# A change to a kernel

A Trainium2 kernel in raw Bass. Each change is traced through the code before it is run; then its result is given, and at the end why.

## The inputs

From the reference program:

~~~python
kernel_name = 'mk_cond_seq_d1_seqx_r4_e9ce3f'
~~~

The reference program's inputs, by name, type and shape:

~~~text
x: float32 [2, 1024, 288]
cond_1152: float32 [2, 288]
L0_cond_w_adaln: float32 [288, 1728]
L0_cond_b_adaln: float32 [1728]
L0_cond_w_qkv: float32 [288, 864]
L0_cond_b_qkv: float32 [864]
L0_cond_w_proj: float32 [288, 288]
L0_cond_b_proj: float32 [288]
L0_cond_w_gate: float32 [288, 4]
L0_cond_w1: float32 [4, 288, 1152]
L0_cond_b1: float32 [4, 1152]
L0_cond_w2: float32 [4, 1152, 288]
L0_cond_b2: float32 [4, 288]
~~~

## The kernel

This version passes the check below. Parts that the changes do not touch are left out, as marked.

~~~python
import math
from contextlib import ExitStack
import concourse.bass as bass
from concourse import mybir
ALU = mybir.AluOpType
ACT = mybir.ActivationFunctionType
AX = mybir.AxisListType
F32 = mybir.dt.float32
F32R = mybir.dt.float32r
F16 = mybir.dt.float16
I32 = mybir.dt.int32
U32 = mybir.dt.uint32
P = 128
B, N, C = 2, 1024, 288
T = B * N
NT = T // P
NH, HD = 16, 18
HP = 32
HA = HD + 1
GH = 4
NG = NH // GH
GG = B * NG
GC = GH * HD
HALF = N // 2
KT = N // P
QT = HALF // P
# ... lines 27 to 37 left out
BIAS_AT = 3 * HP
REM = C - 2 * P
LN_EPS = 1e-6
SCALE = HD ** -0.5
SH_MSA, SC_MSA = 0, C
G_MSA, SH_MLP, SC_MLP = 0, C, 2 * C
PRODUCTS = [(0, 0, 0, 0), (0, 1, 0, 1), (0, 2, 0, 2), (0, 0, 1, 0), (0, 1, 1, 1), (1, 0, 0, 0), (1, 1, 0, 1)]
def f32(ap):
    return ap.bitcast(F32)
def split_weights(eng, hi, lo, raw, done):
# ... lines 48 to 51 left out
    for i, q in enumerate((1, 3)):
        s = slice(q * HP, q * HP + REM)
# ... lines 54 to 56 left out
def load_rows(eng, dst, w, sem):
    eng.dma_start(dst[:, 0:2], w[0:2 * P].rearrange("(k p) n -> p k n", p=P)).then_inc(sem, 16)
    for q in range(4):
        eng.dma_start(dst[q * HP:q * HP + REM, 2], w[2 * P:C]).then_inc(sem, 16)
LOADS = 5
def rounds(*stages, extra=None):
    for r in range(min(0, *(d for d, _ in stages)), NT + max(d for d, _ in stages)):
# ... lines 64 to 68 left out
def build_kernel(nc, x, cond, w_adaln, b_adaln, w_qkv, b_qkv, w_proj, b_proj, w_gate, w1, b1, w2, b2, out):
    outer = ExitStack()
    def sb(stack, name, shape, dt=F32):
        return stack.enter_context(nc.sbuf_tensor(name, shape, dt))
    def far(stack, name, shape, dt=F32):
        return stack.enter_context(nc.sbuf_tensor(name, shape, dt, side="right"))
    def pb(stack, name, shape, dt=F32):
        return stack.enter_context(nc.psum_tensor(name, shape, dt))
    def sem(stack, name):
        return stack.enter_context(nc.semaphore(name))
    o_dram = nc.dram_tensor("o_scratch", (B, 2, P, QT, C), F32, kind="Internal").ap()
# ... lines 80 to 82 left out
    with outer:
# ... lines 84 to 92 left out
        xn_dram = nc.dram_tensor("xn_scratch", (P, NT, WIDE_ROW), F32, kind="Internal").ap()
# ... lines 94 to 99 left out
        with before_experts:
# ... lines 101 to 103 left out
            with setup_and_attention:
                v_aug = sb(setup_and_attention, "v_aug", [P, NT, NH, HA])
                wqk = (sb(setup_and_attention, "wqk_raw", [P, 3, 2, GC]),
                       sb(setup_and_attention, "wqk_hi", [P, 3, 2, GH, HP], F32R),
                       sb(setup_and_attention, "wqk_lo", [P, 2, 2, GH, HP], F32R),
                       sb(setup_and_attention, "bqk", [P, GG, 2]),
                       sem(setup_and_attention, "w_ld"), sem(setup_and_attention, "w_split"),
                       sem(setup_and_attention, "bias_ld"))
                heads = HeadParts(nc, sb, sem, setup_and_attention, x_hi, x_lo, wqk)
                late.stage_in(heads.parts)
                setup(nc, sb, pb, sem, xt, cond, w_adaln, b_adaln, w_qkv, b_qkv, x_hi, x_lo, mod_late, g_mlp, ident,
                      half_neg, v_aug, wqk, heads, outputs_in.tiles)
                late.projection_weights(far, before_experts)
                attention(nc, sb, pb, sem, w_qkv, ident, v_aug, wqk, heads, o_dram, late, outputs_in, mod_late)
# ... lines 118 to 120 left out
class OutputTiles:
# ... lines 122 to 127 left out
    def load(self, sp, t):
        b, half, qt = t // KT, (t % KT) // QT, t % QT
# ... lines 130 to 137 left out
class LateWeights:
# ... lines 139 to 141 left out
    def __init__(self, nc, sem, outer, w_proj, b_proj, w_gate, w1, b1, w2, b2):
# ... lines 143 to 146 left out
        self.tails = nc.dram_tensor("w1_tails", (NE, P, H), F32, kind="Internal").ap()
# ... lines 148 to 161 left out
    def projection_weights(self, far, stack):
        self.wp_hi = [far(stack, f"wp_hi{b}", [P, 3, C], F32R) for b in range(B)]
        self.wp_lo = [far(stack, f"wp_lo{b}", [P, 2, C], F32R) for b in range(B)]
        self.wg = far(stack, "wg", [P, 3, HP])
        self.bp_raw = far(stack, "bp_raw", [2 * HP, C])
        self.bp_g = far(stack, "bp_g", [2 * HP, B, C])
        self.bp = far(stack, "bp", [2 * HP, B, C], F32R)
        self.ones = far(stack, "ones", [2 * HP, P], F32R)
    def add_place(self, flat):
        self.places.append((split_tiles(flat, 3, 2, H, 0), split_tiles(flat, HT, HT, C, 5 * H)))
    def tail_buffers(self, sb, stack):
# ... lines 173 to 175 left out
        self.eb_raw = sb(stack, "eb_raw", [NE * HT, P + HP])
        self.eb_hi = sb(stack, "eb_hi", [NE * HT, P + HP], F32R)
        self.eb_lo = sb(stack, "eb_lo", [NE * HT, P + HP])
    def stage_in(self, parts):
        words = f32(parts[:].rearrange("p a b n -> p (a b n)"))
# ... lines 181 to 186 left out
    def load_tails(self, eng):
        last = self.w1[:, 2 * P:C].rearrange("e r n -> r e n")
        for q in (0, 2, 3):
            eng.dma_start(self.tails[:, q * HP:(q + 1) * HP].rearrange("e r n -> r e n"), last).then_inc(self.tail_ld, 16)
        eng.dma_start(self.eb_raw[:, 0:P], self.b1.rearrange("e (a n) -> (e a) n", n=P)).then_inc(self.eb_ld, 16)
        eng.dma_start(self.eb_raw[:, P:P + HP], self.b2.rearrange("e (a n) -> (e a) n", n=HP)).then_inc(self.eb_ld, 16)
# ... lines 193 to 197 left out
    def store_expert_biases(self, eng):
        eng.wait_ge(self.tail_ld, 48)
        eng.wait_ge(self.eb_ok, 2)
        for e in range(NE):
            s = slice(e * HT, (e + 1) * HT)
            for i, part in enumerate((f32(self.eb_hi[s]), self.eb_lo[s])):
                eng.dma_start(self.tails[e, BIAS_AT + i].rearrange("(a n) -> a n", n=P), part[:, 0:P])\
                   .then_inc(self.tail_st, 16)
                eng.dma_start(self.tails[e, BIAS_AT + 2 + i, 0:C].rearrange("(a n) -> a n", n=HP), part[:, P:P + HP])\
                   .then_inc(self.tail_st, 16)
    def load_tail_chunk(self, eng, i):
        c = slice(i * C, (i + 1) * C)
# ... lines 210 to 220 left out
    def store_tail_chunk(self, eng, i):
        c = slice(i * C, (i + 1) * C)
        eng.wait_ge(self.tl_ok, 2 * (i + 1))
        for e in range(NE):
            eng.dma_start(self.tails[e, HP:2 * HP, c], self.tl_lo[e * REM:(e + 1) * REM]).then_inc(self.tail_st, 16)
    def load_projections(self, eng):
        eng.wait_ge(self.bp_zero, 2)
        for q in range(2):
            eng.dma_start(self.bp_raw[q * HP:q * HP + 1], self.b_proj.rearrange("(a n) -> a n", a=1))\
# ... lines 230 to 237 left out
    def split_projections(self, eng, gate):
        eng.memset(f32(self.ones[:]), 1.0).then_inc(self.bp_ok, 1)
        eng.wait_ge(self.bp_ld, 32)
        eng.tensor_tensor(self.bp_g[:], self.bp_raw[:].unsqueeze(1).broadcast_to([2 * HP, B, C]), gate[0:2 * HP],
# ... lines 242 to 245 left out
        eng.tensor_tensor(self.bp[HP:HP + 1], self.bp_g[HP:HP + 1], f32(self.bp[HP:HP + 1]), ALU.subtract)\
# ... lines 247 to 256 left out
    def load_piece(self, eng, e, i):
# ... lines 258 to 261 left out
        if i < 3:
            c = slice(i * self.PIECE, (i + 1) * self.PIECE)
# ... lines 264 to 268 left out
        else:
            r = slice((i - 3) * self.PIECE, (i - 2) * self.PIECE)
            eng.dma_start(buf[:, :, 0:C], self.w2[e, r].rearrange("(k p) n -> p k n", p=P))\
               .then_inc(self.piece_ld[i % 2], 16)
    def piece(self, e, i):
        (w1s, w2s), raw = self.places[e], self.raw(e, i)
        if i < 3:
            c = slice(i * self.PIECE, (i + 1) * self.PIECE)
            hi, lo = (w[:, :, c] for w in w1s)
        else:
            r = slice(3 * (i - 3), 3 * (i - 2))
# ... lines 280 to 284 left out
    def piece_high(self, act, e, i):
        raw, hi, _ = self.piece(e, i)
# ... lines 287 to 293 left out
    def split_piece(self, pool, e, i):
        raw, hi, _ = self.piece(e, i)
# ... lines 296 to 298 left out
def load_group_weights(sp, w_qkv, wqk_raw, w_ld, g):
# ... lines 300 to 303 left out
    for q in range(4):
        sp.dma_start(wqk_raw[q * HP:q * HP + REM, 2], w_qkv[2 * P:C, 0:2 * C]
                     .rearrange("p (a n) -> p a n", a=2)[:, :, c:c + GC]).then_inc(w_ld, 16)
def split_group_weights(eng, wqk, g):
    wqk_raw, wqk_hi, wqk_lo, _, w_ld, w_split, _ = wqk
    eng.wait_ge(w_ld, 16 * 6 * (g + 1))
    hi = wqk_hi[:, :, :, :, 0:HD].rearrange("p k a h d -> p (k a) h d")
    lo = wqk_lo[:, :, :, :, 0:HD].rearrange("p k a h d -> p (k a) h d")
    raw = wqk_raw[:].rearrange("p k a (h d) -> p (k a) h d", d=HD)
# ... lines 313 to 315 left out
    for i, q in enumerate((1, 3)):
        r = slice(q * HP, q * HP + REM)
# ... lines 318 to 320 left out
class HeadParts:
    Q_LO, Q_HI, K_HI, K_LO = range(4)
    BLOCK = 64
    MAX_ROW = 3 * HD
    STACKS = 3
    def __init__(self, nc, sb, sem, stack, x_hi, x_lo, wqk):
        self.nc, self.x, self.wqk = nc, (x_hi, x_lo), wqk
        self.parts = sb(stack, "parts", [P, 4, 2, HALF], F32R)
        self.proj_f = sb(stack, "proj_f", [P, 2, HALF])
        self.stacks = [sb(stack, f"stack{i}", [P, 2, 2, 2, HALF], F32R) for i in range(2)]
        self.proj_mm = sem(stack, "proj_mm")
        self.proj_ok = sem(stack, "proj_ok")
        self.parts_ok = sem(stack, "parts_ok")
        self.ones_ok = sem(stack, "stack_ones_ok")
        self.stack_ld = [sem(stack, f"stack_ld{h}") for h in range(GH)]
    def parts_count(self, g, u):
        return 4 if g == 0 else 4 + 8 * (g - 1) + 2 * (u + 1)
    def ones_rows(self, pool, i):
        for hh in range(2):
            s = slice(hh * self.BLOCK + HP, (hh + 1) * self.BLOCK)
            pool.memset(f32(self.stacks[i][s, :, 1]), 1.0).then_inc(self.ones_ok, 1)
            pool.wait_ge(self.ones_ok, 2 * i + hh + 1)
    def products(self, g, a, half, bank, some=slice(0, len(PRODUCTS))):
        nc, tok = self.nc, (g // NG) * N + half * HALF
        for i, (xs, xk, ws, wk) in list(enumerate(PRODUCTS))[some]:
            w = self.wqk[1 + ws][:, wk, a].rearrange("p h d -> p (h d)")
            mm = nc.tensor.matmul(bank, w, self.x[xs][:, xk, tok:tok + HALF], start=(i == 0), stop=(i == 6))
        return mm
    def multiply(self, g, u, bank):
        self.products(g, u % 2, u // 2, bank[:]).then_inc(self.proj_mm, 1)
    def high(self, act, g, u, bank):
        half, a = u // 2, u % 2
        act.wait_ge(self.proj_mm, 4 * g + u + 1)
        self.nc.scalar.activation(self.parts[:, (self.Q_HI, self.K_HI)[a], half], bank[:], ACT.Identity,
                                  bias=self.wqk[3][:, g, a:a + 1])
    def whole(self, act, g, u, bank):
        n, a = 4 * g + u, u % 2
        if n >= 2:
            act.wait_ge(self.parts_ok, n - 1)
        self.nc.scalar.activation(self.proj_f[:, u % 2], bank[:], ACT.Identity, bias=self.wqk[3][:, g, a:a + 1])\
            .then_inc(self.proj_ok, 1)
    def low(self, pool, g, u):
        half, a = u // 2, u % 2
# ... lines 364 to 378 stand in the diff
    ctx = ExitStack()
    KC, KN = 96, 3
    wqk_raw, wqk_hi, wqk_lo, bqk, w_ld, w_split, bias_ld = wqk
    with ctx:
        mod_early = sb(ctx, "mod_early", [P, B, 2 * C])
        x_in = sb(ctx, "x_in", [P, NT, C])
        cond_t = sb(ctx, "cond_t", [KC, KN, B])
        sig = sb(ctx, "sig", [KC, KN, B])
        silu = sb(ctx, "silu", [KC, KN, B])
        silu_b = sb(ctx, "silu_b", [KC + 1, KN, B, P])
        wa = sb(ctx, "wa", [KC + 1, KN, MOD])
        bv = sb(ctx, "bv", [P, C])
        wv_raw = sb(ctx, "wv_raw", [P, 3, C])
        wv_hi = sb(ctx, "wv_hi", [P, 3, C], F32R)
        wv_lo = sb(ctx, "wv_lo", [P, 2, C], F32R)
        stats = sb(ctx, "stats", [P, NT, 6])
        mv = sb(ctx, "mv", [P, NT, 2])
        veps = sb(ctx, "veps", [P, NT])
        rstd = sb(ctx, "rstd", [P, NT])
        shift = sb(ctx, "shift", [P, NT])
        xn = sb(ctx, "xn", [P, 2, C])
        xm = sb(ctx, "xm", [P, 2, C])
        mod_ps = [pb(ctx, f"mod_ps{i}", [P, 512]) for i in range(3)]
        t_ps = [pb(ctx, f"t_ps{i}", [P, 3, P]) for i in range(3)]
        v_ps = [pb(ctx, f"v_ps{i}", [P, 512]) for i in range(2)]
# ... lines 404 to 430 left out
        v_ok = sem(ctx, "v_ok")
        MOD_BLOCKS = [(b, j) for b in range(B) for j in (1, 0)] + [(b, j) for b in range(B) for j in range(2, 6)]
        EARLY = 2 * C
        UNITS_AT = (9, 11, 13, 15)
        block = ctx.enter_context(nc.Block())
        @block.sync
        def _(sp):
            for b in range(B):
                sp.dma_start(cond_t[:, :, b], cond[b].rearrange("(k p) -> p k", p=KC)).then_inc(cond_ld, 16)
            for part, cols in enumerate((slice(0, EARLY), slice(EARLY, MOD))):
                sp.dma_start(wa[0:KC, :, cols], w_adaln[:, cols].rearrange("(k p) n -> p k n", p=KC))\
                  .then_inc(wa_ld[part], 16)
                sp.dma_start(wa[KC:KC + 1, KN - 1, cols], b_adaln[cols].rearrange("(a n) -> a n", a=1))\
                  .then_inc(wa_ld[part], 16)
                if part == 0:
                    for i in range(0, NT, 4):
                        sp.dma_start(x_in[:, i:i + 4], xt[:, i:i + 4]).then_inc(x_ld[i // 4], 16)
            load_group_weights(sp, w_qkv, wqk_raw, w_ld, 0)
            sp.wait_ge(bias_zero, 2)
            for h in range(GH):
                for a in range(2):
                    for b in range(B):
                        sp.dma_start(bqk[h * HP:h * HP + HD, b * NG:(b + 1) * NG, a],
                                     b_qkv[a * C:(a + 1) * C].rearrange("(g h d) -> h d g", h=GH, d=HD)[h])\
# ... lines 455 to 461 stand in the diff
            nc.gpsimd.memset(half_neg[:], -0.5).then_inc(const_ok, 1)
            pool.wait_ge(const_ok, 2)
            nc.gpsimd.affine_select(out=ident[:], in_=ident[:], compare_op=ALU.not_equal, fill=1.0, base=0,
                                    pattern=[[-1, P]], channel_multiplier=1).then_inc(const_ok, 1)
            pool.wait_ge(wv_ld, 16 * LOADS)
            split_weights(pool, wv_hi[:], wv_lo[:], wv_raw[:], (wv_ok, 0))
            nc.gpsimd.memset(bqk[:, :, 0], 0.0).then_inc(bias_zero, 1)
            nc.gpsimd.memset(bqk[:, :, 1], 1.0).then_inc(bias_zero, 1)
            nc.gpsimd.memset(f32(wqk_hi[:]), 0.0).then_inc(bias_zero, 1)
            nc.gpsimd.memset(f32(wqk_lo[:]), 0.0).then_inc(bias_zero, 1)
            pool.wait_ge(bias_zero, 4)
            for i in range(2):
                heads.ones_rows(pool, i)
            def roots(b):
                s = slice(b * KT, (b + 1) * KT)
                pool.wait_ge(veps_ok, b + 1)
                nc.gpsimd.tensor_tensor(rstd[:, s], veps[:, s], half_neg[:, s], ALU.pow).then_inc(rstd_ok, 1)
            roots(0)
            def add_shift(t):
                pool.wait_ge(xm_ok, t + 1)
                if t >= 4:
                    pool.wait_ge(t_ok, t - 3)
                nc.gpsimd.tensor_tensor(h[:, t % 4, 0:C], xm[:, t % 2], mod_early[:, t // KT, SH_MSA:SH_MSA + C],
                                        ALU.add).then_inc(h_ok, 1)
            def first_group(r):
# ... lines 487 to 491 left out
                if r - 2 in UNITS_AT:
                    heads.low(pool, 0, UNITS_AT.index(r - 2))
            rounds((2, add_shift), extra=first_group)
        @block.scalar
        def _(act):
            load_rows(act, wv_raw, w_qkv[:, 2 * C:3 * C], wv_ld)
            act.dma_start(bv[:], b_qkv[2 * C:3 * C].rearrange("(a n) -> a n", a=1).broadcast_to([P, C]))\
               .then_inc(bv_ld, 16)
            act.wait_ge(cond_ld, 32)
            nc.scalar.activation(sig[:], cond_t[:], ACT.Exp, scale=-1.0).then_inc(exp_ok, 1)
            def normalise(t):
                act.wait_ge(shift_ok, 2 * (t // KT) + 2)
                if t >= 2:
                    act.wait_ge(xm_ok, t - 1)
                nc.scalar.activation(xn[:, t % 2], x_in[:, t], ACT.Identity, scale=rstd[:, t:t + 1],
                                     bias=shift[:, t:t + 1]).then_inc(xn_ok, 1)
            def remainder(t):
                act.wait_ge(h_ok, t + 1)
                rem = h[:, t % 4, 2 * P:C].unsqueeze(1).broadcast_to([P, 3, REM])
                nc.scalar.copy(h[:, t % 4, C:3 * P].rearrange("p (q c) -> p q c", q=3), rem).then_inc(rem_ok, 1)
            def high_part(t):
                act.wait_ge(t_ok, t + 1)
                nc.scalar.copy(x_hi[:, :, t * P:(t + 1) * P], t_ps[t % 3][:]).then_inc(hi_ok, 1)
            def first_group(r):
                if r - 1 in UNITS_AT:
                    u = UNITS_AT.index(r - 1)
                    if u == 0:
                        act.wait_ge(bias_ld, 16 * 16)
# ... lines 520 to 525 stand in the diff
            nc.vector.memset(v_aug[:, :, :, HD:HA], 1.0)
            dve.wait_ge(exp_ok, 1)
            nc.vector.tensor_scalar(sig[:], sig[:], 1.0, None, ALU.add).then_inc(silu_step, 1)
            dve.wait_ge(silu_step, 1)
            nc.vector.reciprocal(sig[:], sig[:]).then_inc(silu_step, 1)
            dve.wait_ge(silu_step, 2)
            nc.vector.tensor_tensor(silu[:], cond_t[:], sig[:], ALU.mult).then_inc(silu_step, 1)
            dve.wait_ge(silu_step, 3)
            for k in range(KN):
                nc.vector.tensor_copy(silu_b[0:KC, k], silu[:, k].unsqueeze(2).broadcast_to([KC, B, P]))\
                  .then_inc(silu_ok, 1)
            def tile_stats(t):
                dve.wait_ge(x_ld[t // 4], 16)
                nc.vector.bn_stats(stats[:, t], x_in[:, t]).then_inc(stat_ok, 1)
            def tile_moments(t):
                dve.wait_ge(stat_ok, t + 1)
                nc.vector.bn_aggr(mv[:, t], stats[:, t]).then_inc(mv_ok, 1)
            def variances(b):
                s = slice(b * KT, (b + 1) * KT)
                dve.wait_ge(mv_ok, (b + 1) * KT)
                nc.vector.tensor_scalar(veps[:, s], mv[:, s, 1], LN_EPS, None, ALU.add).then_inc(veps_ok, 1)
            def shifts(b):
                s = slice(b * KT, (b + 1) * KT)
                dve.wait_ge(rstd_ok, b + 1)
                nc.vector.tensor_tensor(shift[:, s], mv[:, s, 0], rstd[:, s], ALU.mult).then_inc(shift_ok, 1)
# ... lines 551 to 575 left out
            def low_parts(t):
                s = slice(t * P, (t + 1) * P)
                dve.wait_ge(hi_ok, t + 1)
                nc.vector.tensor_tensor(x_lo[:, :, s], t_ps[t % 3][:, 0:2], f32(x_hi[:, 0:2, s]), ALU.subtract)
                nc.vector.tensor_tensor(x_hi[2 * HP:P, 2, s], t_ps[t % 3][2 * HP:P, 2], f32(x_hi[2 * HP:P, 2, s]),
                                        ALU.subtract).then_inc(lo_ok, 1)
            def values(t):
                dve.wait_ge(v_mm, t + 1)
                nc.vector.tensor_tensor(v_aug[:, t, :, 0:HD], v_ps[t % 2][:, 0:C].rearrange("p (h d) -> p h d", d=HD),
                                        bv[:].rearrange("p (h d) -> p h d", d=HD), ALU.add).then_inc(v_ok, 1)
# ... lines 586 to 599 left out
        def _(pe):
            def modulation(i):
# ... lines 602 to 606 left out
                for k in range(KN):
                    rows = slice(0, KC + (k == KN - 1))
                    mm = nc.tensor.matmul(mod_ps[i % 3][:, 0:C], silu_b[rows, k, b], wa[rows, k, j * C:(j + 1) * C],
# ... lines 610 to 623 left out
            def values(t):
# ... lines 625 to 627 left out
                for i, (xs, xk, ws, wk) in enumerate(PRODUCTS):
# ... lines 629 to 631 left out
            def beside(r):
                if 2 * B + r < len(MOD_BLOCKS):
                    modulation(2 * B + r)
                if r in UNITS_AT:
# ... lines 636 to 639 left out
                    if u >= 2:
                        pe.wait_ge(heads.proj_ok, u - 1)
                    pe.wait_ge(lo_ok, QT * (u // 2 + 1))
                    heads.multiply(0, u, mod_ps[u % 2])
            rounds((11, values), (4, transposes), extra=beside)
STEPS = 2 * KT
PAIRS = GH // 2
BLOCKS = 2 * GH * QT
# ... lines 648 to 651 left out
PROJ_AT = (1, 4, 7, 10)
UNITS = len(PROJ_AT)
def score_item(g, st, h):
    before = sum(GH * STEPS + UNITS * (i + 2 < GG) for i in range(g))
    return UNITS + before + GH * st + h + sum(st > at for at in PROJ_AT if g + 2 < GG)
def proj_item(g, u):
    return u if g == 1 else score_item(g - 2, PROJ_AT[u], GH - 1) + 1
class MaxPlan:
    def __init__(self):
        self.lead, self.steps, self.last = [], [[] for _ in range(STEPS * GG)], []
        self.rows_at, self.out_at, self.count, self.block = {}, {}, 0, 0
        self.maxima(self.lead, BLOCKS)
        self.turn(self.lead, "rows", 0)
        self.maxima(self.lead, AHEAD)
        due = []
        for t, items in enumerate(self.steps):
# ... lines 668 to 670 left out
            for turn in due:
                self.turn(items, "rows", turn)
# ... lines 673 to 678 left out
        self.turn(self.last, "out", 2 * GG - 1)
    def maxima(self, items, upto):
        while self.block < min(upto, 2 * GG * BLOCKS):
            n = PAIR_BLOCKS
            if self.block + n > upto:
                break
            items.append((self.count, "max", self.block // BLOCKS, self.block % BLOCKS, n))
            self.block, self.count = self.block + n, self.count + 1
    def turn(self, items, kind, turn):
        (self.rows_at if kind == "rows" else self.out_at)[turn] = self.count
        items.append((self.count, kind, turn, 0, 0))
        self.count += 1
def attention(nc, sb, pb, sem, w_qkv, ident, v_aug, wqk, heads, o_dram, late, outputs_in, mod_late):
    ctx = ExitStack()
    with ctx:
        wqk_raw, _, _, _, w_ld, w_split, _ = wqk
        proj_mm, parts_ok, stack_ld = heads.proj_mm, heads.parts_ok, heads.stack_ld
        heads.stacks.append(sb(ctx, "stack2", [P, 2, 2, 2, HALF], F32R))
        stack = heads.stacks
        negmax = sb(ctx, "negmax", [P, 2, BLOCKS])
        rowmax = sb(ctx, "rowmax", [P, 2, GH * QT])
        rows_hi = sb(ctx, "rows_hi", [GH * QT, 2, P], F32R)
        rows_lo = sb(ctx, "rows_lo", [GH * QT, 2, P], F32R)
        probs = sb(ctx, "probs", [P, 2, GH, HALF])
# ... lines 703 to 709 stand in the diff
        o_ps = pb(ctx, "o_ps", [P, HALF])
        zero_ok = sem(ctx, "zero_ok")
        max_mm = sem(ctx, "max_mm")
        max_free = sem(ctx, "max_free")
# ... lines 714 to 720 stand in the diff
        o_evac = sem(ctx, "o_evac")
        rsum_ok = sem(ctx, "rsum_ok")
        out_st = outputs_in.stored
        plan = MaxPlan()
        def max_bank(n):
            return m_ps[n % 2][:, 0]
        block = ctx.enter_context(nc.Block())
        @block.sync
        def _(sp):
            def load_w(g):
                if g < GG:
                    sp.wait_ge(w_split, 4 * g)
                    load_group_weights(sp, w_qkv, wqk_raw, w_ld, g)
            def load_stack(g):
                if g >= heads.STACKS:
                    sp.wait_ge(slot_mm, score_item(g - heads.STACKS, STEPS - 1, GH - 1) + 1)
                heads.load_stack(sp, g)
# ... lines 738 to 751 stand in the diff
                c = (g % NG) * GC
                sp.dma_start(o_dram[g // NG, half, :, :, c:c + GC],
# ... lines 754 to 760 stand in the diff
                    store(g - 1, 1)
                load_rows_of_max(g, 1)
                if g == 1:
                    late.load_tails(sp)
                if g == 2:
                    late.store_expert_biases(sp)
                if 2 <= g < 2 + H // C:
                    late.store_tail_chunk(sp, g - 2)
                if 1 <= g < 1 + H // C:
                    late.load_tail_chunk(sp, g - 1)
                if g == GG - 2:
                    for h in range(GH):
                        sp.wait_ge(stack_ld[h], 48 * GG)
                    late.load_projections(sp)
                    for i in (0, 1):
                        late.load_piece(sp, 0, i)
                if g == GG - 1:
                    for i in (4, 5):
                        late.load_piece(sp, 0, i)
                store(g, 0)
                if g + 1 < GG:
                    load_rows_of_max(g + 1, 0)
                if g + 2 < GG:
                    load_stack(g + 2)
                if g == GG - 2:
                    for i in (2, 3):
                        late.load_piece(sp, 0, i)
            for half in range(2):
                sp.wait_ge(out_st[half], 16 * (GG - 1))
            for t in range(outputs_in.BUFS):
                outputs_in.load(sp, t)
            store(GG - 1, 1)
        @block.gpsimd
        def _(pool):
            def split_w(g):
                if g < GG:
                    if g == 1:
                        pool.wait_ge(proj_mm, 4)
                    else:
                        pool.wait_ge(slot_mm, proj_item(g - 1, UNITS - 1) + 1)
                    split_group_weights(pool, wqk, g)
            def parts(g, u):
                half, a = u // 2, u % 2
                hi, lo = ((heads.Q_HI, heads.Q_LO), (heads.K_HI, heads.K_LO))[a]
                pool.wait_ge(slot_free, S_BANKS + proj_item(g, u) + 1)
                if u == 0:
                    for h in range(GH):
                        pool.wait_ge(stack_ld[h], 48 * g)
                nc.gpsimd.tensor_copy(heads.parts[:, hi, half], heads.proj_f[:, u % 2]).then_inc(parts_ok, 1)
# ... lines 810 to 822 stand in the diff
                    late.split_tail_chunk(nc.gpsimd, g - 3)
            pool.wait_ge(slot_mm, proj_item(GG - 1, UNITS - 1) + 1)
            late.split_projections(nc.gpsimd, mod_late[:, :, G_MSA:G_MSA + C])
            for i in range(late.PIECES):
                late.split_piece(nc.gpsimd, 0, i)
        @block.scalar
        def _(act):
            act.sem_inc(slot_free, S_BANKS)
            def project(g, u):
                k = proj_item(g, u)
                act.wait_ge(slot_mm, k + 1)
                act.wait_ge(parts_ok, heads.parts_count(g, u) - 4)
                nc.scalar.activation(heads.proj_f[:, u % 2], s_ps[k % S_BANKS][:], ACT.Identity,
                                     bias=wqk[3][:, g, u % 2:u % 2 + 1]).then_inc(slot_free, 1)
            def exponential(g, st, h):
                k = score_item(g, st, h)
                act.wait_ge(slot_mm, k + 1)
                if h == 0:
                    act.wait_ge(pv_free, 16 * g + st + 1)
                nc.scalar.activation(probs[:, st % 2, h], s_ps[k % S_BANKS][:], ACT.Exp, scale=SCALE)\
                  .then_inc(slot_free, 1)
            def out_of_bank(turn):
                act.wait_ge(pv_free, 2 + KT * (turn + 1))
                if turn >= 2:
                    act.wait_ge(max_mm, plan.out_at[turn - 2] + 1)
# ... lines 848 to 853 stand in the diff
                        exponential(g, st, h)
                    if st == 0 and g >= 1:
                        out_of_bank(2 * g - 1)
                    if st == KT:
                        out_of_bank(2 * g)
                    if st in PROJ_AT and g + 2 < GG:
                        project(g + 2, PROJ_AT.index(st))
            out_of_bank(2 * GG - 1)
        @block.vector
        def _(dve):
            nc.vector.memset(o_ps[:], 0.0).then_inc(zero_ok, 1)
            dve.sem_inc(max_free, 2)
            def maxima(n, turn, first, count):
                half = turn % 2
                dve.wait_ge(max_mm, n + 1)
                nc.vector.tensor_reduce(negmax[:, half, first:first + count], m_ps[n % 2][:], AX.X, ALU.max, negate=True)\
                  .then_inc(max_free, 1)
                if first + count == BLOCKS:
                    dve.wait_ge(max_free, 2 + n + 1)
                    nc.vector.tensor_reduce(rowmax[:, half].rearrange("p (h b) -> p b h", h=2),
                                            negmax[:, half].rearrange("p (b k h) -> p b h k", k=2, h=2), AX.X, ALU.min)\
                      .then_inc(rowmax_ok, 1)
            def rows(n, turn):
                g, half = turn // 2, turn % 2
                bank = max_bank(n)
                dve.wait_ge(max_mm, n + 1)
                if g >= 1:
                    dve.wait_ge(rows_ld[half], 64 * g)
                nc.vector.tensor_copy(rows_hi[:, half], bank[0:GH * QT, 0:P]).then_inc(rows_step, 1)
                dve.wait_ge(rows_step, turn + 1)
                nc.vector.tensor_tensor(rows_lo[:, half], bank[0:GH * QT, 0:P], f32(rows_hi[:, half]),
                                        ALU.subtract).then_inc(max_free, 1)
            def normalise(n, turn):
                g, half = turn // 2, turn % 2
                o = max_bank(n).rearrange("p (t c) -> p t c", c=HP)
                dve.wait_ge(max_mm, n + 1)
                nc.vector.reciprocal(rsum[:, half], o[:, :, HD]).then_inc(rsum_ok, 1)
                dve.wait_ge(rsum_ok, turn + 1)
                if g >= 1:
                    dve.wait_ge(out_st[half], 16 * g)
                nc.vector.tensor_tensor(o_norm[:, half], o[:, :, 0:HD],
                                        rsum[:, half].unsqueeze(2).broadcast_to([P, QT * GH, HD]),
                                        ALU.mult).then_inc(max_free, 1)
            def item(n, kind, turn, first, count):
                if kind == "max":
                    maxima(n, turn, first, count)
                elif kind == "rows":
                    rows(n, turn)
                else:
                    normalise(n, turn)
            for items in (plan.lead, *plan.steps, plan.last):
                for it in items:
                    item(*it)
        @block.tensor
        def _(pe):
            pe.sem_inc(pv_free, 2)
            def project(g, u, some):
                k = proj_item(g, u)
                if some.start == 0:
                    if u == 0:
                        pe.wait_ge(w_split, 4 * (g + 1))
                    pe.wait_ge(slot_free, k + 1)
                mm = heads.products(g, u % 2, u // 2, s_ps[k % S_BANKS][:], some)
                if some.stop == len(PRODUCTS):
                    mm.then_inc(slot_mm, 1)
            def maxima(n, turn, first, count):
                g, half = turn // 2, turn % 2
                s = g % heads.STACKS
                pe.wait_ge(max_free, n + 1)
                for i in range(count):
                    if half == 0 and (first + i) % (BLOCKS // PAIRS) == 0:
                        for hh in range(2):
                            pe.wait_ge(stack_ld[2 * ((first + i) // (BLOCKS // PAIRS)) + hh], 48 * (g + 1))
                    hh, kh, qt, j = ((first + i) % 2, (first + i) // 2 % 2, (first + i) // 4 % QT,
                                     (first + i) // (4 * QT))
                    r = slice(hh * heads.BLOCK, hh * heads.BLOCK + heads.MAX_ROW)
                    mm = nc.tensor.matmul(m_ps[n % 2][:, i], stack[s][r, j, 0, half, qt * P:(qt + 1) * P], stack[s][r, j, 1, kh],
                                          start=True, stop=True)
                mm.then_inc(max_mm, 1)
            def rows(n, turn):
                pe.wait_ge(max_free, n + 1)
                pe.wait_ge(rowmax_ok, turn + 1)
                nc.tensor.transpose(max_bank(n)[0:GH * QT, 0:P], rowmax[:, turn % 2], ident[:]).then_inc(max_mm, 1)
            def outputs(n, turn):
                pe.wait_ge(max_free, n + 1)
                pe.wait_ge(o_evac, turn + 1)
                for t in range(QT):
                    mm = nc.tensor.transpose(max_bank(n)[:, t * P:(t + 1) * P], o_sb[:, turn % 2, t * P:(t + 1) * P],
                                             ident[:])
                mm.then_inc(max_mm, 1)
            def item(n, kind, turn, first, count):
                if kind == "max":
                    maxima(n, turn, first, count)
                elif kind == "rows":
                    rows(n, turn)
                else:
                    outputs(n, turn)
            def scores(g, st, j):
                half, kt, s = st // KT, st % KT, g % heads.STACKS
                if kt == 0:
                    pe.wait_ge(rows_ld[half], 64 * (g + 1))
                for hh in range(2):
                    k = score_item(g, st, 2 * j + hh)
                    pe.wait_ge(slot_free, k + 1)
                    r = slice(hh * heads.BLOCK, hh * heads.BLOCK + heads.MAX_ROW + 2)
                    nc.tensor.matmul(s_ps[k % S_BANKS][:], stack[s][r, j, 1, kt // QT, (kt % QT) * P:(kt % QT + 1) * P],
                                     stack[s][r, j, 0, half], start=True, stop=True).then_inc(slot_mm, 1)
            def values(g, st):
                half, kt = st // KT, st % KT
                pe.wait_ge(slot_free, S_BANKS + score_item(g, st, GH - 1) + 1)
                if kt == 0:
                    n = 2 * g + half
                    if n == 0:
                        pe.wait_ge(zero_ok, 1)
                    else:
                        pe.wait_ge(o_evac, n)
                tile = (g // NG) * KT + kt
                for h in range(GH):
                    mm = nc.tensor.matmul(o_ps[h * HP:h * HP + HA], v_aug[:, tile, (g % NG) * GH + h],
                                          probs[:, st % 2, h], start=(kt == 0), stop=(kt == KT - 1))
# ... lines 974 to 981 stand in the diff
                    scores(g, st, 0)
                    for it in items[:1]:
                        item(*it)
                    if st >= 1:
                        values(g, st - 1)
                    elif g >= 1:
                        values(g - 1, STEPS - 1)
                    scores(g, st, 1)
                    for it in items[1:2]:
                        item(*it)
                    unit = PROJ_AT.index(st) if st in PROJ_AT and g + 2 < GG else None
                    if unit is not None:
                        project(g + 2, unit, slice(0, 4))
                    for it in items[2:]:
                        item(*it)
                    if unit is not None:
                        project(g + 2, unit, slice(4, len(PRODUCTS)))
            values(GG - 1, STEPS - 1)
            for it in plan.last:
                item(*it)
def between(nc, sb, pb, sem, xt, ot, outputs_in, mod_late, ident, half_neg, xn_dram, gate_bank, logits, late, x1_st):
    ctx = ExitStack()
    DEEP = X1_BUFS
    QUAD = P // HP
    PIECES_FROM = 11
    with ctx:
# ... lines 1008 to 1050 left out
        def _(sp):
            def load(t):
                if t >= 4:
                    sp.wait_ge(to_mm, t - 3)
                    if t == KT:
                        for half in range(2):
                            sp.wait_ge(outputs_in.stored[half], 16 * GG)
# ... lines 1058 to 1068 left out
            def piece(r):
                i, odd = divmod(r - PIECES_FROM, 2)
# ... lines 1071 to 1078 left out
        def _(pool):
# ... lines 1080 to 1092 left out
            def piece(r):
                i, odd = divmod(r - PIECES_FROM - 3, 2)
# ... lines 1095 to 1098 left out
        def _(act):
# ... lines 1100 to 1126 left out
            def piece(r):
                i, odd = divmod(r - PIECES_FROM - 3, 2)
# ... lines 1129 to 1133 left out
        def _(dve):
            def attn_low(t):
                dve.wait_ge(ohi_ok, t + 1)
                nc.vector.tensor_tensor(ot_lo[:, t % 3], to_ps[t % 3][:, 0:2], f32(ot_hi[:, t % 3, 0:2]), ALU.subtract)
                nc.vector.tensor_tensor(ot_hi[2 * HP:P, t % 3, 2], to_ps[t % 3][2 * HP:P, 2],
                                        f32(ot_hi[2 * HP:P, t % 3, 2]), ALU.subtract).then_inc(olo_ok, 1)
# ... lines 1140 to 1162 left out
            def logits_of_quad(r):
                q, at = divmod(r - 16, QUAD)
# ... lines 1165 to 1167 left out
                q, at = divmod(r - 18, QUAD)
                if at == QUAD - 1 and 0 <= q < NT // QUAD:
                    dve.wait_ge(quad_mm, 2 * q + 2)
                    nc.vector.tensor_copy(logits[:, q * QUAD:(q + 1) * QUAD],
                                          back_ps.rearrange("p (t e) -> p t e", e=HP)[:, :, 0:NE]).then_inc(quad_ok, 1)
# ... lines 1173 to 1175 left out
        def _(pe):
# ... lines 1177 to 1183 left out
            def project(t):
                pe.wait_ge(olo_ok, t + 1)
                if t == 0:
                    pe.wait_ge(late.wp_ok, 5 * B)
                    pe.wait_ge(late.bp_ok, 5)
                if t >= 2:
                    pe.wait_ge(x1_ok, t - 1)
                nc.tensor.matmul(y_ps[t % 2][:, 0:C], late.ones[:], late.bp[:, t // KT], start=True, stop=False)
                for i, (xs, xk, ws, wk) in enumerate(PRODUCTS):
                    mm = nc.tensor.matmul(y_ps[t % 2][:, 0:C], (ot_hi, ot_lo)[xs][:, t % 3, xk],
                                          (late.wp_hi, late.wp_lo)[ws][t // KT][:, wk],
                                          start=False, stop=(i == 6))
                mm.then_inc(y_mm, 1)
# ... lines 1197 to 1203 left out
            def gate_quad(q):
# ... lines 1205 to 1209 left out
                for k in range(3):
                    for i in range(QUAD):
                        mm = nc.tensor.matmul(quad_ps[i * HP:(i + 1) * HP], late.wg[:, k], x_t[:, q % 2, i, k],
# ... lines 1213 to 1217 left out
            def gates(r):
                q, at = divmod(r - 15, QUAD)
                if at == QUAD - 1 and 0 <= q < NT // QUAD:
                    gate_quad(q)
                q, at = divmod(r - 17, QUAD)
                if at == QUAD - 1 and 0 <= q < NT // QUAD:
                    quad_logits(q)
            rounds((17, lambda t: None), (13, x_transposes), (4, project), (1, attn_transposes), extra=gates)
def mixture(nc, sb, pb, sem, out, xn_dram, g_mlp, ident, gate_bank, logits, late, weights, add_st):
    ctx = ExitStack()
# ... lines 1228 to 1232 left out
    cw_dram = nc.dram_tensor("cw_scratch", (P, NT, NE), F32, kind="Internal").ap()
    cw_rows = cw_dram.rearrange("p t e -> (p t) e")
    with ctx:
# ... lines 1236 to 1356 left out
        def _(sp):
# ... lines 1358 to 1364 left out
        def _(pool):
# ... lines 1366 to 1430 left out
        def _(act):
# ... lines 1432 to 1469 left out
        def _(dve):
# ... lines 1471 to 1474 left out
            for i in range(NE):
                for js, beat in ((slice(0, i), ALU.is_gt), (slice(i + 1, NE), ALU.is_ge)):
# ... lines 1477 to 1569 left out
            for i in range(2 * NE):
                if i >= 2:
                    dve.wait_ge(table_mm, i - 1)
                rows = row_of[:, i // 2, (i % 2) * KT:(i % 2 + 1) * KT]
                nc.vector.tensor_tensor(hot_b[:, i % 2], iota_b[:].unsqueeze(1).broadcast_to(by_row),
                                        rows.unsqueeze(2).broadcast_to(by_row), ALU.is_equal)\
# ... lines 1576 to 1602 left out
            def x_low(j):
                rem = slice(2 * HP, BIAS_AT)
# ... lines 1605 to 1608 left out
            def hidden_low(j):
                for c in range(UP):
                    s = slice(3 * c, 3 * (c + 1))
# ... lines 1612 to 1642 left out
        def _(pe):
# ... lines 1644 to 1667 left out
            def up(j):
# ... lines 1669 to 1677 left out
                for c in range(UP):
                    if j >= 1:
                        pe.wait_ge(gelu_ok, UP * (j - 1) + c + 1)
                    for i, (xs, xk, ws, wk) in enumerate(PRODUCTS):
# ... lines 1682 to 1693 left out
            def down(j):
# ... lines 1695 to 1699 left out
                for ht in range(HT):
                    if ht % 3 == 0:
                        pe.wait_ge(htlo_ok, UP * j + ht // 3 + 1)
                    for i, (hs, ws) in enumerate(((ht_hi, 0), (ht_hi, 1), (ht_lo, 0))):
# ... lines 1704 to 1718 left out
def kernel(**inputs):
# ... lines 1720 to 1724 left out
    for name in _INS:
        a = np.ascontiguousarray(inputs[name])
        arrays[f"in_{name}"] = a
        args.append(nc.dram_tensor(f"in_{name}", a.shape, mybir.dt.from_np(a.dtype), kind="ExternalInput").ap())
    out = nc.dram_tensor("out", (B, N, C), F32, kind="ExternalOutput").ap()
# ... lines 1730 to 1732 left out
~~~

## The check

Each version is built for the chip and then run in the instruction-level simulator with its race detector on. The run must end, and the outputs must be finite and agree with the reference within bounds. A version can fail by a data race, a semaphore race, a deadlock, NaN or inf, wrong values, a read of memory that it has not written, or a refusal by the build. The simulator fills memory that was never written with NaN and refuses most reads of bytes that still belong to an earlier tile.

## Change 1, to the kernel above

~~~diff
--- before.py
+++ after.py
@@ -364,15 +364,15 @@
         pool.wait_ge(self.proj_ok, 4 * g + u + 1)
         pool.tensor_tensor(self.parts[:, (self.Q_LO, self.K_LO)[a], half], self.proj_f[:, u % 2],
                            f32(self.parts[:, (self.Q_HI, self.K_HI)[a], half]), ALU.subtract).then_inc(self.parts_ok, 1)
-    def load_stack(self, sp, g):
-        sp.wait_ge(self.parts_ok, self.parts_count(g, 3))
-        sp.wait_ge(self.ones_ok, 2 * min(g + 1, self.STACKS))
+    def load_stack(self, eng, g, some=range(GH)):
+        eng.wait_ge(self.parts_ok, self.parts_count(g, 3))
+        eng.wait_ge(self.ones_ok, 2 * min(g + 1, self.STACKS))
         kinds = (slice(self.Q_HI, self.K_HI + 1), slice(self.Q_HI, self.K_LO + 1, 2), slice(self.Q_LO, self.K_HI + 1, 2))
-        for h in range(GH):
+        for h in some:
             for q, kind in enumerate(kinds):
                 row = (h % 2) * self.BLOCK + q * HD
-                sp.dma_start(f32(self.stacks[g % self.STACKS][row:row + HD, h // 2]).rearrange("p a b n -> p a (b n)"),
-                             f32(self.parts[h * HP:h * HP + HD, kind]).rearrange("p a b n -> p a (b n)"))\
+                eng.dma_start(f32(self.stacks[g % self.STACKS][row:row + HD, h // 2]).rearrange("p a b n -> p a (b n)"),
+                              f32(self.parts[h * HP:h * HP + HD, kind]).rearrange("p a b n -> p a (b n)"))\
                   .then_inc(self.stack_ld[h], 16)
 def setup(nc, sb, pb, sem, xt, cond, w_adaln, b_adaln, w_qkv, b_qkv, x_hi, x_lo, mod_late, g_mlp, ident, half_neg, v_aug,
           wqk, heads, h):
@@ -455,7 +455,7 @@
                           .then_inc(bias_ld, 16)
             sp.wait_ge(w_split, 4)
             load_group_weights(sp, w_qkv, wqk_raw, w_ld, 1)
-            heads.load_stack(sp, 0)
+            heads.load_stack(sp, 0, (0, 1))
         @block.gpsimd
         def _(pool):
             nc.gpsimd.memset(ident[:], 0.0).then_inc(const_ok, 1)
@@ -520,6 +520,7 @@
                     heads.high(act, 0, u, mod_ps[u % 2])
                     heads.whole(act, 0, u, mod_ps[u % 2])
             rounds((5, high_part), (3, remainder), (0, normalise), extra=first_group)
+            heads.load_stack(act, 0, (2, 3))
         @block.vector
         def _(dve):
             nc.vector.memset(silu_b[KC:KC + 1, KN - 1], 1.0).then_inc(silu_ok, 1)
@@ -703,7 +704,6 @@
         o_sb = sb(ctx, "o_sb", [P, 2, HALF])
         rsum = sb(ctx, "rsum", [P, 2, QT * GH])
         o_norm = sb(ctx, "o_norm", [P, 2, QT * GH, HD])
-        rows_dram = nc.dram_tensor("rows_scratch", (GG, 2, 2, 2, PAIRS * QT, P), F32, kind="Internal").ap()
         late.tail_buffers(sb, ctx)
         s_ps = [pb(ctx, f"s_ps{i}", [P, HALF]) for i in range(S_BANKS)]
         m_ps = [pb(ctx, f"m_ps{i}", [P, 2, HALF]) for i in range(2)]
@@ -714,7 +714,6 @@
         rowmax_ok = sem(ctx, "rowmax_ok")
         rows_step = sem(ctx, "rows_step")
         rows_ld = [sem(ctx, f"rows_ld{i}") for i in range(2)]
-        rows_st = [sem(ctx, f"rows_st{i}") for i in range(2)]
         slot_mm = sem(ctx, "slot_mm")
         slot_free = sem(ctx, "slot_free")
         pv_free = sem(ctx, "pv_free")
@@ -738,14 +737,12 @@
             def load_rows_of_max(g, half):
                 sp.wait_ge(max_free, 2 + plan.rows_at[2 * g + half] + 1)
                 for part, rows in enumerate((rows_hi, rows_lo)):
-                    sp.dma_start(rows_dram[g, half, part].rearrange("a b n -> (a b) n"), f32(rows[:, half]))\
-                      .then_inc(rows_st[half], 16)
-                sp.wait_ge(rows_st[half], 32 * (g + 1))
-                for part in range(2):
                     for hh in range(2):
                         row = hh * heads.BLOCK + heads.MAX_ROW + part
-                        sp.dma_start(f32(stack[g % heads.STACKS][row:row + 1, :, 0, half]),
-                                     rows_dram[g, half, part, hh].rearrange("(a j t) n -> a j (t n)", a=1, j=PAIRS))\
+                        r = slice(hh * PAIRS * QT, (hh + 1) * PAIRS * QT)
+                        sp.dma_start(f32(stack[g % heads.STACKS][row:row + 1, :, 0, half])
+                                     .rearrange("a j (t n) -> a j t n", t=QT),
+                                     f32(rows[r, half]).rearrange("(a j t) n -> a j t n", a=1, j=PAIRS))\
                           .then_inc(rows_ld[half], 16)
             def store(g, half):
                 sp.wait_ge(max_free, 2 + plan.out_at[2 * g + half] + 1)
@@ -754,7 +751,7 @@
                              o_norm[:, half].rearrange("p (t h) d -> p t (h d)", h=GH)).then_inc(out_st[half], 16)
             load_w(2)
             load_rows_of_max(0, 0)
-            load_stack(1)
+            heads.load_stack(sp, 1, (2, 3))
             for g in range(GG):
                 load_w(g + 3)
                 if g >= 1:
@@ -810,13 +807,14 @@
                 pool.wait_ge(parts_ok, heads.parts_count(g, u) - 1)
                 nc.gpsimd.tensor_tensor(heads.parts[:, lo, half], heads.proj_f[:, u % 2],
                                         f32(heads.parts[:, hi, half]), ALU.subtract).then_inc(parts_ok, 1)
-            heads.ones_rows(pool, 2)
             split_w(1)
             late.clear_bias_rows(nc.gpsimd)
             for g in range(1, GG):
                 for u in range(UNITS):
                     parts(g, u)
                 split_w(g + 1)
+                if g == 1:
+                    heads.ones_rows(pool, 2)
                 if g - 2 == 1:
                     late.split_expert_biases(nc.gpsimd)
                 if 1 <= g - 2 < 1 + H // C:
@@ -848,6 +846,7 @@
                 nc.scalar.copy(o_sb[:, turn % 2], o_ps[:]).then_inc(o_evac, 1)
             for u in range(UNITS):
                 project(1, u)
+            heads.load_stack(act, 1, (0, 1))
             for g in range(GG):
                 for st in range(STEPS):
                     for h in range(GH):
@@ -974,8 +973,9 @@
                 mm.then_inc(pv_free, 1)
             for i, it in enumerate(plan.lead):
                 item(*it)
-                if i in (2, 5, 8, 11):
-                    project(1, i // 3, slice(0, len(PRODUCTS)))
+                if 3 <= i < 3 + 2 * UNITS:
+                    unit, second = divmod(i - 3, 2)
+                    project(1, unit, slice(4, len(PRODUCTS)) if second else slice(0, 4))
             for g in range(GG):
                 for st in range(STEPS):
                     items = plan.steps[STEPS * g + st]
~~~

### Trace

1. Hunks in order.
   - `load_stack` takes an engine and a head subset `some`. It touches `stacks`, `parts` and `stack_ld[h]`.
   - In setup, SP loads heads 0 and 1 of group 0, and ACT loads heads 2 and 3 after its rounds.
   - `rows_dram` and `rows_st` go. `load_rows_of_max` copies `rows_hi`/`rows_lo` straight into stack rows 54 and 55.
   - In attention, SP loads heads 2 and 3 of group 1 and ACT loads heads 0 and 1 after its four projections.
   - `ones_rows(pool, 2)` moves behind `split_w(2)`.
   - PE's four lead projections become half units at lead items 3 to 10.

2. Group 0 loads. Both engines wait `parts_ok` >= 4 and `ones_ok` >= 2. ACT's own `high` write carries no increment. Is it finished when ACT's DMA reads it? Pool's `low` reads that half after `proj_ok`, raised by the later `whole` on ACT's FIFO, and only then raises `parts_ok`. The fourth count therefore covers all parts. ACT waits after its last `whole`, and Pool's `low` needs nothing from ACT's later code, so no cycle forms. The lost neighbour `sp.wait_ge(w_split, 4)` guarded the raw weight buffer, which these DMAs do not read.

3. Counts on `stack_ld[h]`: three DMAs of 16 per head make 48 per group. `stack_ld[0]` receives group 0 from SP and group 1 from ACT. Could they overlap? ACT's group 1 load waits `parts_count(1, 3)` = 4 + 0 + 8 = 12. Pool reaches 5 only after `pool.wait_ge(stack_ld[h], 48 * g)` with g = 1, for all four heads. Group 0 has landed on every head before any group 1 load starts. For group 2 the wait is 96 and the load waits for 20, the same chain. The last groups are all on SP, with 8 more counts each.

4. Can ACT's wait for 12 hold up its own producers? ACT's `project(1, u)` waits `parts_ok` >= 2, 4, 6, 8. Pool needs `slot_free` >= S_BANKS + u + 1, given by those projections. After `project(1, 3)` Pool can finish parts 9 to 12 without ACT. PE's scores of group 0 wait for ACT's exponentials only later. SP waits for the same 12 before group 0's second row loads. Nothing on the path to 12 needs those row loads, because the projections sit in the lead and Pool's `split_w(1)` uses weights SP queued in setup.

5. Moved ones rows. Groups 0 and 1 need `ones_ok` 2 and 4, both from setup. Group 2 needs 6. Pool order is parts(1, 0..3), `split_w(2)`, then the two memsets. `split_w(2)` waits `slot_mm` >= 4 and `w_ld` >= 288. SP issues `load_w(2)` first, which needs `w_split` 8 from `split_w(1)`. SP's `load_w(3)` needs `w_split` 12 from `split_w(2)`, which has its weights by then. SP reaches `load_stack(2)` later, so 6 arrives. The memset writes index 1 of rows 32 to 63 and 96 to 127, while the DMA overwrites rows up to 53 after the wait. Scores read rows 54 and 55, which keep 1.0.

6. PE's lead. BLOCKS = 2*4*4 = 32. `m_ps` holds two blocks per item, so the first 32 blocks supply about 16 items (the PAIR_BLOCKS line is left out). Items 3 to 10 give units 0,0,1,1,2,2,3,3 with slices 0:4 and 4:7. The first half waits `slot_free` u + 1, and the second raises `slot_mm`. An accumulation stays open while maxima run between, but those write `m_ps`, other banks than `s_ps`, so the PSUM rule on `first_mm` clearing one bank is not crossed. Unit order on `slot_mm` stays 1 to 4, before any score. Item 8 (j = 1) waits for heads 2 and 3 of group 0, which setup loaded.

7. Removed row bounce. The waits gone are `rows_st` >= 32(g+1), which protected the DRAM scratch. The source is still guarded by `max_free` at 2 + rows_at + 1, raised by the `rows_lo` subtraction. That op follows `rows_step`, raised by the `rows_hi` copy. Reuse of `rows_hi` waits `rows_ld[half]` >= 64g: 2 parts * 2 hh * 16 = 64 still, and the increments now come from the DMAs that read `rows_hi` directly. Successive groups of one half cannot mix, because that DVE wait precedes the `max_free` SP needs.

8. Row mapping. `rowmax` is laid out (h b) with h = hh and b = 4j + qt. After the transpose, partition 8hh + 4j + t holds 128 maxima. `r` is 0:8 or 8:16; source shape after the split is [1, 2, 4, 128]. The destination [1, 2, 512] becomes [1, 2, 4, 128]. The shapes agree, and the values match the old `(a j t) n` reading.

9. Is the split source legal? Steps are a: 8 rows, size 1; j: 4 rows; t: 1 row; n: 1 element. The Trainium skill (DMA page) says an SBUF-side pattern whose non-leading dimension steps whole partitions builds and runs but mis-addresses on the chip. Taken as written, t = 1 would read 256 elements on in the same partition, past the row of `rows_hi` (2*128 elements); t = 2 lands 512 on, possibly in unwritten bytes. Two facts weigh against it. The a dimension has size 1, and j and t are one contiguous run: 4 rows = 4 * 1 row, so the source is exactly [row, 8][1, 128], with partitions in the leading dimension. Flat indexing of the pattern also gives the right partitions. Whether the lowering merges them is not shown, so this stays open as the main risk.

10. Write-after-read on stack rows 54 and 55: for g >= 3 SP has already waited `slot_mm` for the last score of g - 3 in `load_stack(g)`, earlier in SP's own stream. PE's scores wait `rows_ld` 64(g+1). Both hold without the bounce.

11. Weighing. Semaphore counts, orders and slots close in every split load. The riskiest access is the direct read `f32(rows[r, half])` with the partition axis split in three. Its ordering closes with `max_free` and `rows_ld`; its addressing closes only if contiguous partitions are read flat or merged. If it does not, an out-of-row read in the first row load fails first. The forecast is a pass, with that doubt kept.

Verdict before the run: it passes the check (chance of passing: 64 in 100).

### Result

The version was refused by the build.

~~~text
AssertionError: Cannot rearrange SBTensorHandle or PSumTensorHandle across different partitions
  line 117, in build_kernel: attention(nc, sb, pb, sem, w_qkv, ident, v_aug, wqk, heads, o_dram, late, outputs_in, mod_late)
  line 727, in attention: @block.sync
  line 753, in _: load_rows_of_max(0, 0)
  line 745, in load_rows_of_max: f32(rows[r, half]).rearrange("(a j t) n -> a j t n", a=1, j=PAIRS))\
~~~

## Trying a fix

The build refuses `f32(rows[r, half]).rearrange("(a j t) n -> a j t n", a=1, j=PAIRS)` in `load_rows_of_max(0, 0)`. The first axis of `rows[r, half]` is the partition axis: 8 partitions of 128 elements. The pattern splits it into 1, PAIRS = 2 and QT = 4, so partitions would lie on later axes. The old code split `rows_dram`, where rows are flat; the change moved that split onto an SBUF tensor. Step 9 doubted this source but expected it to build. A repair can keep the direct copy and give each source partition its own DMA: row 8*hh + 4*j + t goes to elements t*P to (t+1)*P of pair j. The loads then number 2*2*8 = 32, so both `rows_ld` waits need 512 in place of 64. The new `load_stack` patterns merge only free axes.

~~~diff
--- before.py
+++ after.py
@@ -740,9 +740,9 @@
                     for hh in range(2):
                         row = hh * heads.BLOCK + heads.MAX_ROW + part
-                        r = slice(hh * PAIRS * QT, (hh + 1) * PAIRS * QT)
-                        sp.dma_start(f32(stack[g % heads.STACKS][row:row + 1, :, 0, half])
-                                     .rearrange("a j (t n) -> a j t n", t=QT),
-                                     f32(rows[r, half]).rearrange("(a j t) n -> a j t n", a=1, j=PAIRS))\
-                          .then_inc(rows_ld[half], 16)
+                        for i in range(PAIRS * QT):
+                            j, t = divmod(i, QT)
+                            p = hh * PAIRS * QT + i
+                            sp.dma_start(f32(stack[g % heads.STACKS][row:row + 1, j, 0, half, t * P:(t + 1) * P]),
+                                         f32(rows[p:p + 1, half])).then_inc(rows_ld[half], 16)
             def store(g, half):
                 sp.wait_ge(max_free, 2 + plan.out_at[2 * g + half] + 1)
@@ -878,5 +878,5 @@
                 dve.wait_ge(max_mm, n + 1)
                 if g >= 1:
-                    dve.wait_ge(rows_ld[half], 64 * g)
+                    dve.wait_ge(rows_ld[half], 64 * PAIRS * QT * g)
                 nc.vector.tensor_copy(rows_hi[:, half], bank[0:GH * QT, 0:P]).then_inc(rows_step, 1)
                 dve.wait_ge(rows_step, turn + 1)
@@ -951,5 +951,5 @@
                 half, kt, s = st // KT, st % KT, g % heads.STACKS
                 if kt == 0:
-                    pe.wait_ge(rows_ld[half], 64 * (g + 1))
+                    pe.wait_ge(rows_ld[half], 64 * PAIRS * QT * (g + 1))
                 for hh in range(2):
                     k = score_item(g, st, 2 * j + hh)
~~~

Each DMA now copies [1, 128] to [1, 128] with no split of partitions. The 32 loads fill the same rows 54 and 55, and DVE and PE wait for all of them. `rows_ld[half]` reaches 512*8 = 4096, a larger count than before, and SP queues many more DMAs; a limit on either would be the new risk. A fault hidden behind the refusal, in the split stack loads or PE's half units, weighs a little more. Chance of passing: 82 in 100.

The patched version passed the check.

The run confirms that one DMA per source partition, with `rows_ld` counted to 512 per group, builds and passes; the patched version was not run on a chip. The patch cures the fault and keeps the direct copy. It gives up the four larger loads per call: 32 loads of one row each now stand in their place. The 32 loads fill rows 54 and 55 of both 64-row blocks, so rows 118 and 119 as well as the two that the try names. A repair did not have to keep the direct copy: restoring `rows_dram`, which was not run, would be another place to mend, at the price of that copy.

## Why change 1 failed

The rule comes from the message: the builder does not let a rearrange of an SBTensorHandle or PSumTensorHandle go across different partitions, as this split of the partition axis does. The Trainium skill's DMA page advises, for blocking of this kind, separate DMAs or the DRAM side. Before the change these lines had the second, since the split stood on `rows_dram[g, half, part, hh]`, where the rows are flat. The patched version takes the first.

On a chip. The build refuses this version, so no program exists and nothing reaches a chip.

The trace in hindsight. Step 9 found the right expression and asked "Is the split source legal?", then argued that j and t form one contiguous run and that "Flat indexing of the pattern also gives the right partitions". It treated legality as a question of how the pattern would be lowered. Whether the builder lets an on-chip partition axis be split at all was not asked. Contiguous addresses do not answer that, since the assertion is about rearranging across partitions. Step 11 kept the same frame: for this access it foresaw "an out-of-row read in the first row load", and not a refusal by the build.

The diff showed the warning: the removed lines put this split on a DRAM scratch, and the neighbouring SBUF rearranges, such as `"p a b n -> p a (b n)"`, keep the partition axis whole. The cited page's advice, separate DMAs or the DRAM side, was not weighed against a change that had deleted the DRAM side.

Step 8 compared shapes and values, so "The shapes agree" was true and beside the point. The orders of the split stack loads and of PE's half units, which steps 2 to 6 defended, stayed in the patched version, and it passed.

To carry over. When a change removes a DRAM bounce and moves its rearrange onto the on-chip tensor, check whether the pattern rearranges across partitions, as a group that spreads the partition axis over several axes does. Matching shapes and contiguous partitions do not make that split acceptable to the builder.
